# A change to a kernel

A Trainium2 kernel in raw Bass for eight cores. Each change is traced through the code before it is run; then its result is given, and at the end why.

## The inputs

From the reference program:

~~~python
kernel_name = 'mk_sandwich_d1_jaxref_1024_826f98'
def setup_inputs(seed: int = 0):
    np.random.seed(seed)
    _w = jnp.asarray
    def _L0_attn_setup():
        import math
        import jax, jax.numpy as jnp
        import numpy as np
        N_HEAD = 16
        STEP_DIM = 4
        def _make_mask(T):
            m = jnp.tril(jnp.ones((T, T), dtype=jnp.float32))
            cols = jnp.arange(T)
            keep_col = cols % STEP_DIM != STEP_DIM - 1
            return m * keep_col[None, :].astype(jnp.float32)
        key = jax.random.key(seed)
        ks = jax.random.split(key, 9)
        B, T, C = (2, 2048, 1024)
        s = 1.0 / math.sqrt(C)
        return {'x': jax.random.normal(ks[0], (B, T, C), dtype=jnp.float32), 'Wq': jax.random.normal(ks[1], (C, C), dtype=jnp.float32) * s, 'bq': jnp.zeros((C,), dtype=jnp.float32), 'Wk': jax.random.normal(ks[2], (C, C), dtype=jnp.float32) * s, 'bk': jnp.zeros((C,), dtype=jnp.float32), 'Wv': jax.random.normal(ks[3], (C, C), dtype=jnp.float32) * s, 'bv': jnp.zeros((C,), dtype=jnp.float32), 'Wp': jax.random.normal(ks[4], (C, C), dtype=jnp.float32) * s, 'bp': jnp.zeros((C,), dtype=jnp.float32)}
    _L0_attn_in = _L0_attn_setup()
    def _L0_ffn_setup():
        import jax, jax.numpy as jnp
        import numpy as np
        NUM_OPS, B, T, D = (8, 8, 512, 1024)
        key = jax.random.key(seed)
        k1, k2, k3, k4 = jax.random.split(key, 4)
        x = jax.random.normal(k1, (B, T, D), dtype=jnp.float32)
        W = jax.random.normal(k2, (NUM_OPS, D, D), dtype=jnp.float32) * 0.02
        b = jnp.zeros((NUM_OPS, D), dtype=jnp.float32)
        logits = 0.001 * jax.random.normal(k3, (NUM_OPS,), dtype=jnp.float32)
        u = jax.random.uniform(k4, (NUM_OPS,), dtype=jnp.float32, minval=1e-06, maxval=1.0 - 1e-06)
        return {'x': x, 'W': W, 'b': b, 'logits': logits, 'u': u}
    _L0_ffn_in = _L0_ffn_setup()
    _d = {
        "L0_attn_x": _L0_attn_in["x"],
        "L0_attn_Wq": _L0_attn_in["Wq"],
        "L0_attn_bq": _L0_attn_in["bq"],
        "L0_attn_Wk": _L0_attn_in["Wk"],
        "L0_attn_bk": _L0_attn_in["bk"],
        "L0_attn_Wv": _L0_attn_in["Wv"],
        "L0_attn_bv": _L0_attn_in["bv"],
        "L0_attn_Wp": _L0_attn_in["Wp"],
        "L0_attn_bp": _L0_attn_in["bp"],
        "L0_ffn_W": _L0_ffn_in["W"],
        "L0_ffn_b": _L0_ffn_in["b"],
        "L0_ffn_logits": _L0_ffn_in["logits"],
        "L0_ffn_u": _L0_ffn_in["u"],
    }
    _x0 = _d["L0_attn_x"]
    _d["L0_attn_x"] = jax.random.normal(jax.random.fold_in(jax.random.key(seed), 1), (4, 4096, 1024), dtype=_x0.dtype)
    del _x0
    return _d
~~~

## The kernel

This version passes the check below. Parts that the changes do not touch are left out, as marked.

~~~python
import numpy as np
import ml_dtypes
import concourse.bass as bass
import concourse.mybir as mybir
from concourse.bass_utils import run_bass_kernel_spmd
from concourse.bass_core_rust import IndirectOffsetOnAxis
F32 = mybir.dt.float32
BF16 = mybir.dt.bfloat16
I32 = mybir.dt.int32
AF = mybir.ActivationFunctionType
ALU = mybir.AluOpType
AX = mybir.AxisListType
B, T, C, H, D = 4, 4096, 1024, 16, 64
# ... lines 14 to 20 left out
BAND = 86
# ... lines 22 to 26 left out
        key = 128 * j + np.arange(128)
# ... lines 28 to 31 left out
def steps_of(t):
    full = [[(c, 512, 0)] for c in range(6 * t)]
    diag = []
    for js in DIAG:
        off, parts = 0, []
# ... lines 37 to 41 left out
STEPS = []
# ... lines 43 to 48 left out
NP = len(STEPS) // 2
# ... lines 50 to 108 left out
def turned_units(u):
    return (*u, 0), (*u, 1)
# ... lines 111 to 113 left out
    return next((j for j in range(i - 1, -1, -1) if bank(j) == bank(i)), None)
# ... lines 115 to 125 left out
TILES = token_tiles()
# ... lines 127 to 132 left out
def token_order(text):
    out, i = [], 0
    text = "".join(text)
    while i < len(text):
        j = i + 1
        while j < len(text) and text[j].isdigit():
            j += 1
        out += [text[i]] * int(text[i + 1:j] or 1)
        i = j
    return out
def pe_queue():
    lead = [("turnin", u[1]) if u[0] == "T" else ("unit", (u, 0, slots(u))) for u in lead_units()]
    fills = pieces(singles(second_half())) + [x for n in range(1, 4) for x in pieces(proj_units(n))] + pieces(post_units())
    keys = {
        "fill": iter(lead + fills),
        "small": iter([("unit", (u, 0, 1)) for u in
                       [("N", "Q", 0, 1), ("C", 0, 1)] + [u for n in range(1, 4) for u in norm_units(n)]]),
        "token": iter([("turn", ("T", i)) for i in range(10, 40)]),
# ... lines 151 to 161 stand in the diff
        if kind == "unit" and part[1] == 0:
            out += part[0][1:] if part[0][0] == "P" else part[:1]
        if kind == "turn":
            halves = turned_units(part)
            out += halves if bank(len(out)) == 0 else halves[::-1]
    return out
def keys_in_turn():
    turn = {e: {} for e in ("dve", "act", "pool", "sp")}
    def job(engine, kind, *keys):
        turn[engine].setdefault(kind, []).extend(keys)
# ... lines 172 to 182 left out
        else:
            job("dve", "zadd" if u[0] == "O" else "fadd", u[1:])
    for _, kind, part in PE_Q:
# ... lines 186 to 192 stand in the diff
    job("dve", "ones", 0)
    for kind in ("stats", "apply"):
        job("dve", kind, *range(40))
    for kind in ("zstat", "x1", "xstat", "ln3"):
        job("dve", kind, *range(12))
    for kind in ("fstat", "final", "finish"):
        job("dve", kind, *range(10))
    for kind in ("zinv", "ynorm"):
        job("dve", kind, *range(32))
    for kind in ("tailz", "tailx"):
# ... lines 203 to 209 left out
    for kind in ("rstd", "feature"):
        turn["act"][kind] = list(range(10)) + turn["act"].get(kind, [])
    job("act", "exp", *range(2 * NP))
    for kind in ("tailzroot", "tailln", "tailcopy"):
        job("act", kind, *TAIL[2:])
    for kind in ("tailfroot", "tailout"):
# ... lines 216 to 220 left out
    for kind in ("wp", "wf"):
# ... lines 222 to 224 left out
    for kind in ("zroot", "x1root"):
# ... lines 226 to 228 left out
    job("sp", "consts", 0, 1, 2)
    job("sp", "token", *range(40))
    for kind in ("bcol", "brow", "biases"):
        job("sp", kind, 0)
    job("sp", "resid", *range(14))
    job("sp", "residx", 14, 15)
    job("sp", "store", *range(10))
    job("sp", "tailstore", *TAIL)
    return turn
NAMES = {
    "dve": {"f": "fixed", "s": "stats", "a": "apply", "q": "square", "n": "norm", "e": "evict", "l": "select",
            "b": "bound", "c": "cmax", "g": "negc", "z": "zinv", "o": "ynorm", "O": "ones",
            "d": "zadd", "t": "zstat", "x": "x1", "X": "xstat", "L": "ln3", "F": "fadd", "S": "fstat",
            "i": "final", "h": "finish", "T": "tailfs", "A": "tailz", "I": "tailx", "D": "tailadd",
            "r": "feature", "u": "turned", "y": "yturned", "C": "tailcopy", "Y": "ylast"},
    "act": {"w": "warm", "r": "rstd", "f": "feature", "e": "evict", "g": "gumbel", "c": "croot", "x": "exp",
            "t": "tailfroot", "a": "tailout", "i": "tailzroot", "l": "tailln",
            "u": "turned", "y": "yturned", "C": "tailcopy", "Y": "ylast"},
    "pool": {"l": "load", "r": "rstd", "m": "mask", "w": "wp", "f": "wf", "z": "zroot", "x": "x1root", "b": "bf",
             "o": "froot", "i": "biasrow", "t": "tailadd"},
    "sp": {"c": "consts", "t": "token", "i": "biases", "r": "resid", "s": "store", "l": "bcol", "w": "brow",
# ... lines 250 to 281 stand in the diff
TAKEN += [("U", s) for s in range(12)] + [("Y", k) for k in range(31)]
TAKERS = dict(zip(TAKEN, token_order(TAKEN_BY)))
def in_order(engine, turn):
    names, keys = NAMES[engine], {kind: iter(found) for kind, found in turn.items()}
    return [(i, names[c], next(keys[names[c]])) for i, c in enumerate(token_order(ORDER[engine]))]
TURN = keys_in_turn()
DVE_Q, ACT_Q, POOL_Q, SP_Q = [in_order(e, TURN[e]) for e in ("dve", "act", "pool", "sp")]
def numbers(queue, *kinds):
    out = {}
    for _, kind, key in queue:
        if kind in kinds:
# ... lines 293 to 298 stand in the diff
EVD_N = numbers(DVE_Q, "evict")
EVA_N = numbers(ACT_Q, "evict")
TURNED = {letter: (numbers(DVE_Q, kind), numbers(ACT_Q, kind))
          for letter, kind in (("T", "feature"), ("U", "turned"), ("Y", "yturned"))}
# ... lines 303 to 308 left out
BOUND_N = {}
for _, _kind, _key in DVE_Q:
# ... lines 311 to 315 left out
def build_nc():
# ... lines 317 to 355 left out
    Ksb = sb("Ksb", [128, 8, 8, 384], BF16)
# ... lines 357 to 361 left out
    Pr = sb("Pr", [128, 4, 2, 512], BF16)
# ... lines 363 to 374 left out
    half = sb("half", [128, 1], F32)
# ... lines 376 to 393 left out
    fmQ = over("fmQ", [128, 8, 512], BF16, "Ksb", 6 * 6144)
    xs_lead = xs_in + [over(f"xq{i}", [128, C], F32, "QY", 8192 + 4096 * i) for i in range(6)] + [over("xz", [128, C], F32, "Yp")]
    tok = [over(f"tok{i}", [128, C], BF16, "Ksb", 6 * 6144 + 8192 + 2048 * i) for i in range(2)]
# ... lines 397 to 412 left out
    ln3sT = [over(f"ln3sT{j}", [128, 8, 128], BF16, "QY", o) for j, o in enumerate((20480, 22528, 6144))] + [ln3T[0]]
# ... lines 414 to 416 left out
        return s % 4 if s < 14 else s - 10
    sps = [nc.alloc_psum_tensor(f"sps{i}", [128, 2, 512], F32) for i in range(2)]
# ... lines 419 to 425 stand in the diff
    s_tok = [sem(f"s_tok{i}") for i in range(3)]
    s_turnin = sem("s_turnin")
    s_turned = {letter: (sem(f"s_{name}d"), sem(f"s_{name}a"))
                for letter, name in (("T", "feat"), ("U", "rows"), ("Y", "yrow"))}
    s_cbf = sem("s_cbf")
    s_const = sem("s_const")
# ... lines 432 to 447 left out
    s_var = sem("s_var")
    s_rlead = sem("s_rlead")
# ... lines 450 to 455 stand in the diff
    s_norm = sem("s_norm")
    s_bnd = sem("s_bnd")
# ... lines 458 to 462 left out
    s_exp = sem("s_exp")
# ... lines 464 to 513 left out
    def evicted(u):
        if u[0] in "KQV":
            return (s_eva, EVA_N[u]) if u in EVA_N else (s_evd, EVD_N[u])
        if u[0] in "TUY":
            by = int(u[1] in TURNED[u[0]][1])
            return s_turned[u[0]][by], TURNED[u[0]][by][u[1]]
        if u[0] == "N":
            return s_norm, NORM_N[u]
# ... lines 522 to 527 stand in the diff
            engine.wait_ge(s_unit, max(UNIT_N["Q", row // 512 - 1, e] for e in range(8)))
        if what == "kv" and row >= 768:
            g = row // 384 - 2
            engine.wait_ge(s_unit, max(UNIT_N[u] for u in [("K", g, e) for e in range(8)] +
                                       [("V", g, sc, h) for sc in range(3) for h in range(2)]))
    def fm_view(i):
        _, _, slot, col = TILES[i]
# ... lines 535 to 542 stand in the diff
        return flat[:, :, 0:128 * blocks].rearrange("p a (c f) -> p a c f", f=128)
    def turned_place(u):
        if u[0] == "T":
            whole = fm_view(u[1])
        elif u[0] == "U":
            whole = ln3T[u[1] % 2][:]
        else:
            whole = QY[:, u[1] // 8, u[1] % 8, :].rearrange("p (b f) -> p b f", b=4)
        return whole.rearrange("p c (a f) -> p a c f", a=2)
    def turn_bank(i):
        return sps[i % 2][:, (i // 2) % 2, :].bitcast(BF16).rearrange("p (c f) -> p c f", c=8)
    def tensor_engine():
        PE = nc.tensor
        def wait_turned(letter, keys):
            for by in range(2):
                done = [TURNED[letter][by][i] for i in keys if i in TURNED[letter][by]]
                if done:
                    PE.wait_ge(s_turned[letter][by], max(done))
        def turnin(i):
            PE.wait_ge(s_apply, i + 1)
            if i >= 4:
                wait_turned("T", [i - 4])
            for c in range(8):
                mm = PE.transpose(turn_bank(i)[:, c, :], tok[i % 2][:, 128 * c:128 * c + 128], cbf[:, 160:288])
            mm.then_inc(s_turnin, 1)
        def bank_free(n):
            if bank_before(n - 1) is not None:
                free_sem, free_n = evicted(UNITS[bank_before(n - 1)])
                PE.wait_ge(free_sem, free_n)
        met = set()
        def inputs_ready(u):
            if u[0] in "KV" and ("KV", u[1]) not in met:
                met.add(("KV", u[1]))
                wait_turned("T", range(KV_TILE[u[1]], KV_TILE[u[1]] + 3))
            if u[0] == "Q" and ("Q", u[1]) not in met:
                met.add(("Q", u[1]))
                wait_turned("T", range(Q_TILE[u[1]], Q_TILE[u[1]] + 4))
            if u[0] == "O" and u[1] % 4 == 0 and u[2] == 0:
                wait_turned("Y", range(8 * (u[1] // 4), 8 * (u[1] // 4) + 8))
            if u[0] == "F" and u[2] == 0:
                wait_turned("U", [u[1]])
        def weights_ready(u):
            for r in range(2):
                if u[0] in "KQ" and u[1] == 0 and u[2] % 4 == 0:
                    PE.wait_ge(s_w["wk" if u[0] == "K" else "wq", u[2] // 4, r], 16)
                if u[0] == "V" and u[1:3] == (0, 0):
                    PE.wait_ge(s_w["wv", u[3], r], 16)
        def operands(u, c):
            if u[0] == "K":
                _, g, e = u
# ... lines 593 to 595 left out
            if u[0] == "V":
                _, g, sc, eh = u
                return fm[g % 2][:, c, 128 * sc:128 * sc + 128], wvb[:, c, 512 * eh:512 * eh + 512]
            _, s, eh = u
# ... lines 600 to 607 left out
        def pair(part):
# ... lines 609 to 615 left out
            for j in range(j0, j1):
# ... lines 617 to 623 left out
                if j < 8:
                    half_product(a, c, 0, True)
                    mm = half_product(b, c, 1, True)
                    if j == 7:
                        mm.then_inc(s_pairhalf, 1)
# ... lines 629 to 631 left out
            if j1 == 16:
                done_a.then_inc(s_unit, 1)
                done_b.then_inc(s_unit, 1)
        def unit(part):
# ... lines 636 to 639 left out
            ps = pj[bank(n - 1)]
            bank_free(n)
            if u[0] in "KQV":
                inputs_ready(u)
                weights_ready(u)
                for c in range(8):
                    lhs, rhs = operands(u, c)
                    w = 384 if u[0] == "K" else 512
                    mm = PE.matmul(ps[:, 0:w], lhs, rhs, start=(c == 0), stop=(c == 7))
            elif u[0] == "N":
                w = 384 if u[1] == "K" else 512
                PE.wait_ge(s_sq, SQ_N[u])
                for j in range(4):
                    mm = PE.matmul(ps[32 * j:32 * j + 32, 0:w], cbf[:, 0:32], ksq[:, w * j:w * j + w],
                                   start=True, stop=True, tile_position=(0, 32 * j))
            else:
                _, n0, h = u
                a, b = 4 * h, 4 * h + 4
                PE.wait_ge(s_bnd, BOUND_N[n0, h] + 3)
                mm = PE.matmul(ps[:, a:b], cbf[:, 32:160], prodm[:, a:b], start=True, stop=True)
            mm.then_inc(s_unit, 1)
        def turn(u):
            kind, i = u
            if kind == "T":
                rows, blocks = tok[i % 2], 8
                PE.wait_ge(s_apply, i + 1)
            elif kind == "U":
                rows, blocks = ln3, 8
                PE.wait_ge(s_ln3, i + 1)
# ... lines 669 to 697 stand in the diff
            needed = [(*u, x) for u in (("K", 2 * t), ("K", 2 * t + 1), ("Q", t)) for x in range(e, e + 4)]
            for numbers_of, ev_sem in ((EVA_N, s_eva), (EVD_N, s_evd)):
                done = [numbers_of[u] for u in needed if u in numbers_of]
                if done:
                    PE.wait_ge(ev_sem, max(done))
        def pv_ready(s):
            k, parts = STEPS[s]
            t, hp = k // 8, k % 8
            if k == 0:
                for c, _, _ in parts:
                    PE.wait_ge(s_evd, EVD_N["V", c // 3, c % 3, 0])
            if s == 0:
                for i in range(LEAD - 4, LEAD):
                    if bank(i) > 1:
                        ev_sem, ev_n = evicted(UNITS[i])
                        PE.wait_ge(ev_sem, ev_n)
            if s == 2 * FIRST[k]:
                if k and hp % 4 == 0:
                    PE.wait_ge(s_evd, max(EVD_N["V", g, sc, hp // 4] for g in (2 * t, 2 * t + 1) for sc in range(3)))
                if t == 3 and hp == 0:
# ... lines 718 to 722 left out
            else:
                PE.wait_ge(s_exp, s + 1)
        def pv(s, part):
            k, parts = STEPS[s]
            hp = k % 8
# ... lines 728 to 734 left out
            for i, (c, w, off) in enumerate(parts):
                for b in range(0, w, 128):
                    m = min(128, w - b)
                    first = begins and part != 1 and i == 0 and b == 0
                    for low, high, hd in rows:
                        h, at = 2 * hp + hd, 512 * hd + 65 * (b // 128)
                        mm = PE.matmul(yab[0:m, at:at + 65],
# ... lines 742 to 745 left out
            mm.then_inc(s_pv if part > 0 else s_pvhalf, 1)
        def tail_begin(s):
            if s == 12:
                PE.wait_ge(s_brow, 96)
                wait_turned("Y", range(24, 31))
            if s < 14:
                PE.wait_ge(s_exp, 2 * NP - 13 + s)
# ... lines 753 to 767 left out
        def y_last():
            PE.wait_ge(s_ynorm, 32)
            for b in range(4):
                mm = PE.transpose(flip_view(yab[:].rearrange("p (a f) -> p a f", a=2), 2)[:, b // 2, b % 2, :],
                                  Yp[:, 3, 128 * b:128 * b + 128], cbf[:, 160:288])
            mm.then_inc(s_yflip, 1)
        def tail_turn(s):
            PE.wait_ge(s_tln, s - 11)
            for c in range(8):
                mm = PE.transpose(flip_view(tail_ps[s - 10], 4)[:, c // 4, c % 4, :],
                                  ln3s[s % 2][:, 128 * c:128 * c + 128], cbf[:, 160:288])
            mm.then_inc(s_tflip, 1)
        def tail_f(s):
            if s == 10:
                PE.wait_ge(s_brow, 96)
                PE.wait_ge(s_fadd, FADD_N[9, 1])
                wait_turned("U", [11])
                wait_turned("Y", range(24, 31))
            if s == 11:
                PE.wait_ge(s_tdone, 2)
            if s < 12:
                wait_turned("U", [s])
# ... lines 790 to 793 left out
            for eh in range(2):
                bank = tail_ps[s - 10][:, eh, :]
                PE.matmul(bank, bsel[:], brow[:, 1, 512 * eh:512 * eh + 512], start=True, stop=False)
                for c in range(8):
                    mm = PE.matmul(bank, turned[:, c, :], wfb[:, c, 512 * eh:512 * eh + 512],
                                   start=False, stop=(c == 7))
                mm.then_inc(s_ft, 1)
        PE.wait_ge(s_cbf, 16)
        for _, kind, key in PE_Q:
# ... lines 803 to 805 left out
                turnin(key)
            elif kind == "qk":
# ... lines 808 to 814 stand in the diff
            elif kind == "tailt":
                tail_turn(key)
# ... lines 817 to 822 left out
    def vector_engine():
        V = nc.vector
# ... lines 825 to 834 left out
        def apply(i):
            st = lnst[:, i % 2, :]
            if i < 10:
                V.wait_ge(s_rlead, i + 1)
# ... lines 839 to 845 stand in the diff
                            op0=ALU.subtract, op1=ALU.mult).then_inc(s_apply, 1)
        def evict(u):
            ps = pj[bank(UNIT_N[u] - 1)]
# ... lines 849 to 855 stand in the diff
                if u == ("V", 0, 0, 0):
                    V.wait_ge(s_bv, 16)
                dst = Vsb[:, 3 * g + sc, :].rearrange("p (h c) -> p h c", c=65)[:, 8 * eh:8 * eh + 8, 0:64]
                V.tensor_tensor(out=dst, in0=ps[:].rearrange("p (h c) -> p h c", c=64),
                                in1=bvb[:, 512 * eh:512 * eh + 512].rearrange("p (h c) -> p h c", c=64),
                                op=ALU.add).then_inc(s_evd, 1)
            elif u[0] == "K":
                _, g, e = u
                V.tensor_scalar(out=Ksb[:, g, e, :], in0=ps[:, 0:384], scalar1=bkc[:, e:e + 1], scalar2=None,
                                op0=ALU.add).then_inc(s_evd, 1)
            else:
                _, t, e = u
                V.tensor_scalar(out=QY[:, t, e, :], in0=ps[:], scalar1=bqc[:, e:e + 1], scalar2=None,
                                op0=ALU.add).then_inc(s_evd, 1)
        def square(u):
            _, what, n, half = u
            for numbers_of, ev_sem in ((EVA_N, s_eva), (EVD_N, s_evd)):
                done = [numbers_of[what, n, e] for e in range(4 * half, 4 * half + 4) if (what, n, e) in numbers_of]
                if done:
                    V.wait_ge(ev_sem, max(done))
            if SQ_N[u] > 1:
                V.wait_ge(s_unit, UNIT_N[SQUARES[SQ_N[u] - 2]])
            if what == "K":
                src = Ksb[:, n, 4 * half:4 * half + 4, :].rearrange("p e f -> p (e f)")
                V.tensor_tensor(out=ksq[:, 0:1536], in0=src, in1=src, op=ALU.mult).then_inc(s_sq, 1)
            else:
                src = QY[:, n, 4 * half:4 * half + 4, :].rearrange("p e f -> p (e f)")
                V.tensor_tensor(out=ksq[:], in0=src, in1=src, op=ALU.mult).then_inc(s_sq, 1)
        def norm(u):
            _, what, n, half = u
            ps = pj[bank(UNIT_N[u] - 1)]
            V.wait_ge(s_unit, UNIT_N[u])
            if what == "K":
                V.reduce_max(out=nkm[:, half, n:n + 1], in_=ps[:, 0:384], axis=AX.X).then_inc(s_norm, 1)
            else:
                V.reduce_max(out=nqm[:, half:half + 1], in_=ps[:], axis=AX.X).then_inc(s_norm, 1)
        def bound(key):
            n, h = key
            done = BOUND_N[key]
            V.wait_ge(s_norm, max(NORM_N["N", w, m, h] for w, m in (("K", 2 * n), ("K", 2 * n + 1), ("Q", n))))
            V.reduce_max(out=dgt[:, h:h + 1], in_=nkm[:, h, 0:2 * n + 2], axis=AX.X).then_inc(s_bnd, 1)
            V.wait_ge(s_bnd, done + 1)
            V.tensor_tensor(out=dgt[:, 2 + h:3 + h], in0=dgt[:, h:h + 1], in1=nqm[:, h:h + 1], op=ALU.mult).then_inc(s_bnd, 1)
            V.wait_ge(s_bnd, done + 2)
            V.tensor_scalar(out=prodm[:, 4 * h:4 * h + 4], in0=cfs[:, 16 + 4 * h:20 + 4 * h],
                            scalar1=dgt[:, 2 + h:3 + h], scalar2=None, op0=ALU.mult).then_inc(s_bnd, 1)
        def cmax(key):
            n, which = key
            a, b = 4 * which, 4 * which + 4
            V.wait_ge(s_unit, UNIT_N["C", n, which])
# ... lines 906 to 933 left out
        def sums(k):
            return yab[:].rearrange("p (h f) -> p h f", h=2)[:, :, 0:260].rearrange("p h (b c) -> p h b c", c=65)
        def zinv(k):
            V.wait_ge(s_pv, 2 * LAST[k] + 2)
            V.reciprocal(out=zi[:, k % 2, :].rearrange("p (h b) -> p h b", h=2),
                         in_=sums(k)[:, :, :, 64]).then_inc(s_zinv, 1)
# ... lines 940 to 946 stand in the diff
                                     in1=zi[:, k % 2, 4 * hd:4 * hd + 4].unsqueeze(2).broadcast_to([128, 4, 64]),
                                     op=ALU.mult)
            op.then_inc(s_ynorm, 1)
        def zadd(key):
# ... lines 951 to 954 left out
            V.wait_ge(s_unit, UNIT_N[u])
# ... lines 956 to 958 left out
            V.tensor_tensor(out=zf[:, 512 * eh:512 * eh + 512], in0=pj[bank(UNIT_N[u] - 1)][:],
# ... lines 960 to 980 left out
            V.bn_aggr(out=xt[:, 12:14], in_=xt[:, 0:12]).then_inc(s_xstat, 1)
        def layer3(s):
# ... lines 983 to 989 stand in the diff
            s, eh = key
            u = ("F", s, eh)
            if u == ("F", 0, 0):
                V.wait_ge(s_bf, 16)
            V.wait_ge(s_unit, UNIT_N[u])
            if s > 0:
                V.wait_ge(s_fin, 2 * s - 1)
            V.tensor_tensor(out=ff[:, 512 * eh:512 * eh + 512], in0=pj[bank(UNIT_N[u] - 1)][:],
# ... lines 998 to 1017 left out
        def tail_z(s):
            j = s - 10
            for eh in range(2):
                V.wait_ge(s_ot, 2 * (s - 12) + eh + 1)
                V.bn_stats(out=tst[:, j, 6 * eh:6 * eh + 6], in_=tail_ps[j][:, eh, :]).then_inc(s_tzbn, 1)
            V.wait_ge(s_tzbn, 2 * j - 2)
            V.bn_aggr(out=tst[:, j, 12:14], in_=tst[:, j, 0:12]).then_inc(s_tzst, 1)
        def tail_x(s):
# ... lines 1026 to 1029 left out
            V.scalar_tensor_tensor(out=x, in0=tail_ps[j], scalar=st[:, 15:16], in1=x,
# ... lines 1031 to 1040 left out
        def tail_fs(s):
            j = s - 10
            for eh in range(2):
                V.wait_ge(s_ft, 2 * j + eh + 1)
                V.bn_stats(out=tst[:, j, 32 + 6 * eh:38 + 6 * eh], in_=tail_ps[j][:, eh, :]).then_inc(s_tfbn, 1)
# ... lines 1046 to 1052 left out
                                in1=tmp[s - 10][:, 512 * eh:512 * eh + 512], op=ALU.add).then_inc(s_tadd15, 1)
        def turned(u):
            if u[0] == "U" and u[1] >= 2:
# ... lines 1056 to 1063 stand in the diff
        def y_last():
            V.wait_ge(s_yflip, 1)
            V.tensor_copy(out=QY[:, 3, 7, 0:256].rearrange("p (b f) -> p b f", b=2),
                          in_=flip_view(yab[:].rearrange("p (a f) -> p a f", a=2), 2)[:, 0]).then_inc(s_ylast, 1)
        for _, kind, key in DVE_Q:
# ... lines 1069 to 1077 left out
            elif kind == "select":
                V.wait_ge(s_const, 48)
# ... lines 1080 to 1126 left out
            elif kind == "turned":
                turned(("U", key))
            elif kind == "yturned":
                turned(("Y", key))
# ... lines 1131 to 1136 left out
    def scalar_engine():
        A = nc.scalar
        def rstd(i):
# ... lines 1140 to 1144 left out
            A.activation(out=st[:, 15:16], in_=st[:, 14:15], func=AF.Exp, scale=-0.5).then_inc(s_rlead, 1)
        def feature(i):
            if i >= 10:
                return turned(("T", i))
            A.wait_ge(s_turnin, i + 1)
            A.activation(out=fm_view(i), in_=turn_bank(i), func=AF.Copy).then_inc(s_turned["T"][1], 1)
        def turned(u):
            if u[0] == "U" and u[1] >= 2:
# ... lines 1153 to 1160 stand in the diff
            A.activation(out=ln3sT[s - 12][:, 4:8, :], in_=flip_view(tail_ps[s - 10], 4)[:, 1],
                         func=AF.Copy).then_inc(s_tcopy[1], 1)
        def y_last():
            A.wait_ge(s_yflip, 1)
            A.activation(out=QY[:, 3, 7, 256:512].rearrange("p (b f) -> p b f", b=2),
                         in_=flip_view(yab[:].rearrange("p (a f) -> p a f", a=2), 2)[:, 1],
                         func=AF.Copy).then_inc(s_ylast, 1)
        def evict(u):
            ps = pj[bank(UNIT_N[u] - 1)]
# ... lines 1170 to 1176 stand in the diff
                A.activation(out=Ksb[:, g, e, :], in_=ps[:, 0:384], func=AF.Identity,
                             bias=bkc[:, e:e + 1], scale=1.0).then_inc(s_eva, 1)
            else:
                _, t, e = u
                A.activation(out=QY[:, t, e, :], in_=ps[:], func=AF.Identity,
                             bias=bqc[:, e:e + 1], scale=1.0).then_inc(s_eva, 1)
        def croot(key):
# ... lines 1184 to 1187 left out
            A.activation(out=cc[:, a:b], in_=cc[:, a:b], func=AF.Exp, scale=0.5, bias=cst[:, 1:2]).then_inc(s_croot, 1)
        def exp(s):
            k, parts = STEPS[s]
            wide = sum(w for _, w, _ in parts)
            if s == 2 * FIRST[k] and k % 4 == 0:
                A.wait_ge(s_negc, NEGC_N[k // 8, k % 8 // 4])
# ... lines 1194 to 1200 stand in the diff
            A.wait_ge(s_tzst, s - 11)
            A.activation(out=st[:, 14:15], in_=st[:, 13:14], func=AF.Ln, bias=cst[:, 0:1],
                         scale=1.0).then_inc(s_tzlog, 1)
            A.wait_ge(s_tzlog, s - 11)
            A.activation(out=st[:, 15:16], in_=st[:, 14:15], func=AF.Exp, scale=-0.5).then_inc(s_tzroot, 1)
        def tail_ln(s):
# ... lines 1207 to 1211 left out
            A.activation(out=st[:, 31:32], in_=st[:, 30:31], func=AF.Exp, scale=-0.5).then_inc(s_txroot, 1)
# ... lines 1213 to 1220 left out
        def tail_froot(s):
# ... lines 1222 to 1226 left out
            A.activation(out=st[:, 47:48], in_=st[:, 46:47], func=AF.Exp, scale=-0.5).then_inc(s_tfroot, 1)
# ... lines 1228 to 1245 left out
        for _, kind, key in ACT_Q:
# ... lines 1247 to 1281 left out
    def pool_engine():
# ... lines 1283 to 1292 left out
        def root(st, done):
# ... lines 1294 to 1297 left out
            G.tensor_tensor(out=st[:, 15:16], in0=st[:, 14:15], in1=half[:], op=ALU.pow).then_inc(done, 1)
# ... lines 1299 to 1310 left out
        def mask(s):
# ... lines 1312 to 1314 left out
            G.wait_ge(s_exp, s + 1)
            for c, w, off in parts:
                j = c - 6 * (k // 8)
                view = Pr[:, s % 4, :, off + w - BAND:off + w]
# ... lines 1319 to 1321 left out
        def bias_ground():
            G.wait_ge(s_unit, UNIT_N["O", 3, 1])
# ... lines 1324 to 1341 left out
        for _, kind, key in POOL_Q:
# ... lines 1343 to 1350 left out
            elif kind == "load":
                if key == 0:
                    G.memset(half[:], -0.5).then_inc(s_half, 1)
# ... lines 1354 to 1365 left out
            elif kind == "wp":
                G.wait_ge(s_unit, ALL_N["Q"])
                G.wait_ge(s_exp, 2 * BASE[2] + 25 + 9 * key)
                G.dma_start(out=wpb[:, key, :], in_=wp_d[128 * key:128 * key + 128, :]).then_inc(s_wp[key], 16)
            elif kind == "wf":
                G.wait_ge(s_sel, 8)
                G.wait_ge(s_unit, ALL_N["K"])
                G.wait_ge(s_exp, 2 * BASE[3] - 31 + 5 * key)
# ... lines 1374 to 1376 left out
            else:
                G.wait_ge(s_unit, ALL_N["V"])
                G.wait_ge(s_exp, 2 * BASE[3] + 31)
                G.indirect_dma_start(out=bfb[:], out_offset=None, in_=bf_d,
                                     in_offset=IndirectOffsetOnAxis(gidx[:, 0:1], 0)).then_inc(s_bf, 16)
    def sync_engine():
        S = nc.sync
        def token(i):
            what, row, _, _ = TILES[i]
# ... lines 1386 to 1397 left out
        for _, kind, key in SP_Q:
# ... lines 1399 to 1405 left out
            elif kind == "consts":
                S.dma_start(out=lub[:], in_=lu_d[0].partition_broadcast(128)).then_inc(s_lu, 16)
                S.dma_start(out=cfs[:], in_=cf_c).then_inc(s_const, 16)
                S.dma_start(out=bqc[:], in_=bq_d).then_inc(s_const, 16)
                S.dma_start(out=bkc[:], in_=bk_d).then_inc(s_const, 16)
            elif kind == "bcol":
                S.wait_ge(s_unit, UNIT_N["O", 3, 1])
# ... lines 1413 to 1420 left out
            elif kind == "biases":
                S.wait_ge(s_unit, ALL_N["V"])
                S.dma_start(out=bpb[:], in_=bp_d[0].partition_broadcast(128)).then_inc(s_bp, 16)
            elif kind == "resid":
                if key < 4:
                    S.wait_ge(s_unit, max(ALL_N.values()))
                    S.wait_ge(s_exp, 2 * BASE[3] + 5 + 6 * key)
# ... lines 1428 to 1430 left out
            elif kind == "residx":
                S.wait_ge(s_unit, UNIT_N["O", 7, 1])
                S.wait_ge(s_exp, 2 * BASE[3] + 61)
# ... lines 1434 to 1485 left out
    for core in range(8):
# ... lines 1487 to 1498 left out
    for core in range(8):
# ... lines 1500 to 1502 left out
~~~

## The check

Each version is built for the chip and then run in the instruction-level simulator with its race detector on. The run must end, and the outputs must be finite and agree with the reference within bounds. A version can fail by a data race, a semaphore race, a deadlock, NaN or inf, wrong values, a read of memory that it has not written, or a refusal by the build. The simulator fills memory that was never written with NaN and refuses most reads of bytes that still belong to an earlier tile.

## Change 1, to the kernel above

~~~diff
--- before.py
+++ after.py
@@ -151,11 +151,15 @@
         "row": iter([("turn", ("U", s)) for s in range(12)]),
         "y": iter([("turn", ("Y", k)) for k in range(31)]),
         "qk": iter([("qk", s) for s in range(2 * NP)]),
-        "pv": iter([("pv", (s, j)) for s in range(2 * NP) for j in (2,)]),
+        "pv": iter([("pv", (s, j)) for s in range(2 * NP) for j in ((0, 1) if s + 3 < 2 * NP else (2,))]),
         "end": iter(end_stream()),
     }
     names = {"f": "fill", "n": "small", "t": "token", "u": "row", "y": "y", "q": "qk", "p": "pv", "e": "end"}
-    return [(i, *next(keys[names[c]])) for i, c in enumerate(token_order(ORDER["pe"]))]
+    queue = []
+    for i, c in enumerate(token_order(ORDER["pe"])):
+        kind, key = next(keys[names[c.lower()]])
+        queue.append((i, "scoreturn" if c.isupper() else kind, key))
+    return queue
 def units_of(queue):
     out = []
     for _, kind, part in queue:
@@ -186,7 +190,7 @@
         if kind == "unit" and part[2] == slots(part[0]):
             for u in part_units(part[0]):
                 after_unit(u)
-        if kind == "turn":
+        if kind in ("turn", "scoreturn"):
             job(taker(part), {"T": "feature", "U": "turned", "Y": "yturned"}[part[0]], part[1])
     job("dve", "fixed", 0)
     job("dve", "select", 0)
@@ -250,32 +254,39 @@
            "a": "tailstore", "e": "residx"},
 }
 ORDER = {
-    "pe": ("f40qqf12nqqpptqqpnqptqqtpqpptpqqtqppypqyqptqqtqp4tqypqypqtqpf4qqf4qptqf4pf4qpppyqnqppyqppqf4qpf4pppy"
-           "yf8t4f24nf32tttf20qqf4nf8nnf4qf4qqnpqpf4qpf4qqpppf4qpf4qqpptpqqnqpqtpppqpntqpqypqf4qqf4qpppf4qqf4qp4"
-           "yqpnqpqf4qqf4qp4f4qqf4qppqptpqpqtpqpqtpqqptpqqyqppqyppqpf4qpf4qqppf4qf4qqppf4qf4qqppnppyqpqpf4qqf4qp"
-           "pqpf4qqf4qpf4qpf4qp4yqpf4qqf4qpqppptqqpptqpqptqpqpyqpqpf4pf4pf8yqqnf8nnf4qf4qqnqf8ppf4qpf4qqp4f4qpf4"
-           "qqpptqpqpnqpqtpqqpnqtpqf4qqf4p4yqpqf4qqf4qp4f4qqf4qppqpnpqpf4qqf4qppqf4qqf4p4yqpqf4qpfffqfqpppqffqfp"
-           "pqfpqfpqfpqffqpqnpqfffqfqpfpppfqpfqpfqpqpyqpqf4qqffppqfppqfqpqpfffqfqpfqffqp4fqpqpyqpfffqfqpfqfpqfpq"
-           "fpqppqffqffqpfqfppqffqpppqypqpffqfqfpfqfpqfpqfpqppqffqfpqfqpffqfqfpppnqffqppqfppqfpqfpqffqfqpppnqpnq"
-           "pyqpnqpqf4qqf4qpppffqfpqfpqfpqfpqfpqfpqppqypqpf4qqffppfqfpqpqfqfpqfpqfqfpqfpppqfpqfpqpnqpqpqpyqpqnp"
-           "f4qqf4qppqppqpqpqpqpqqpqf4qqf4pqppuppqpqypqpqpf4qqf4qppqppqpuqpqpqpf4qqf4qpqppuqqpqpf4qqf4pfqfp4ffqp"
-           "fqpfqpfqpfqpqpuqpqpqpyqpqpf4qqfffqfpqpppuqpqqpf4qqffpfqfqp4yqpqpffqfqfppqfpqfpqfqfppqpqupqpqpqf4qqff"
-           "fqfp4qffqpfqpfqfqffqfp4yqpqpqupqpqpqf4qqffppqfppqfpqpqpffqfqfppqfpqfqfpqfpqpqffqfqfp4ffqpfqpfqpqpuqp"
-           "qpqpyqpqpf4qqfffqfpqpppuqpqpqf4qqffppqfpfqqpppqypqpqpf4qqffppqfpqfpqpqpuqpqpqpf4qqfffqfpqpppfqfqfpqf"
-           "pqfpqffqfqp4yqpqpqupqpqpqf4qqf4qp4fqfpqfpqfqfpqfpqfpqfpppupe19"),
-    "dve": ("fssaasasassaleaeeqeeneeqeneeqsneasqeaenseseaaeeessqeanabescesge6qeenbracszaograszosasazroaszosasaase"
-            "zsoaseqzonyzoezoyerarasrasseaseqene7rarassaeseqeenqbeecngqeeneeqrzaonsbacsgaysezoeqynezoerarasrzaoys"
-            "saseeqzoenyeezeoeeyeezoasrarasezoeeqynqbeecngqeene6qranObrcrzgoeeyeeqeeneezoeeyeeqeenzoeeyeezoeeyeez"
-            "oeeyeeqeeznobqeecngqyneezoeeyeeqzoddtnbycgxddXtLxzdodXutyLxXFFSuLihddtuxXFzFoLSihddtuxyXLFFSuihzoddt"
-            "yxXLFFSuihddtxzXoFFLSyiuhddtxXFFzLoSihddtuxyXLFFSuihzoddtyxXLFFSuihddtxXzoFFLSyiuhddtxXLFFSzuoihTYTA"
-            "IAAIIACITCTCTCTD"),
-    "act": ("wrrffrfrrrgefffeeererfrfrffeecx7cfxxxfxfxyxyxxxfxfxyxyxfxxxexfxexyx6eyefe4feecx7exxxex5fxcxfx4exxxe"
-            "x6ex4ex6fx5yxxxexxxexxxex6ex12fx7yxecx18cx89cx35cx162YtatialiiCllilCtaCtaCtata"),
-    "pool": ("l12r4m7rmmmrmrmmrm4rmrmmrmmmrmrrm8r7m4rrm4rm8rrrmmrm10rmmmrm9wwwm4wmwmmmwmmmwmwm10fmmf7zm4xzxzbxomim"
-             "mmzixozxmmmomzxom4zxozm4xozxmommmzxommmzmxozmxmmmot5"),
-    "sp": ("t10ccct30ir4slrwsrsrsrsreesrsrsrsrsra6"),
+    "pe": ("f40qqf9pfffnqqpptpqqnpptqpqptqpptqp4qpptqqypppqtp4qpyqptqpppqtppqppqyqf4pf4pqp4tppqtqpppyppqpyqfqfff"
+           "qpf4qpf8pqp4npppqyqpypppfffpf4pfppttTTyf24nf32TTTf24qnf8nnqf4qf4qqnpqppfpfffqpf4ppqppfffpfpqf4pqptpp"
+           "pqnppqpqtpqpqppnpptppqppqypqfpfffqf4qpppqpf4qf4pppqpf8qqpnppqypppfffpfpqqfpfffpqppptpqtpqtpqppqppptq"
+           "pqyppqppf4qpfpfpfpfppqf4pqpffpffpqpfffpfqf4qpnqfpqfffqpf4pppqyppf4qfpfffqp6fpqffpfqpf4pppqpqf8pqqtpq"
+           "pptqpppqptqppffppqfpYpfppffqfqfpppqffpffpqf8pqf4ppqppnpqpqypppqnnpqppfqfffpqfpfffpppnpqpqf4qpf4pqppp"
+           "qyqpppf4qpfqfffqp4f4qpf4pqppqptpqpnqqptp5npqtppqppypqpffpffpqqfppfffpqppf4qpfpfffqpppqfffqfpfpqfppqp"
+           "ppfqfqpppqnpppqpyppqpffpqffqfqppfppqffppqpppqpfpqpffqpfqpfpfqfpfqp4qpfqfffqpfppfpfpqppqppfqppqppypqp"
+           "pnqpqfpfpqfppfqppfpqffqpfppqpqpfpqfpfqpfqfffpqppfp4qppypqpfpqpfpfqpfqppfpqfpfqpfpqpppqpfqpfqpfpqpfpq"
+           "pfpffqfpppqppqpypppqfqpffpfqfppqppfqppfqppfppqpqpfqffpqfpqpfpfqppfpfppqqfffqpfpqpfpfpfppqppfpqppqppp"
+           "qypqpnppqpfqfpfppqfpqpfqfqppffpppqpqpnnpqyqp4npqppfqpffpqfqpfppfqffp4qqffpqpffqpfpqppfpqffpqp4qppffq"
+           "pffqffpfppqppfpqqypppffppqfppfqfqppfpfpfqpfqfpqfppfqqpfpfpqpfpfqpppqqpnppqqpyqp4nppqp4fqfpqfpfppqfqp"
+           "pffpqpfqpppqpppqpfpqpfqpppqfpfqqpfffpqpqppfpqppqppqppqquppqpppypppfqpfqffppqpffpqqfp4qppqpqpfppqqp4q"
+           "ppqupppqpfqppfffqqpf4qppupppqqppf4qf4qpqfpfppfppfppqppffqppfqpppqpfqUppqppyqppfqffpqfpfppqfqfppfppqp"
+           "ppqppfqfUpfppqfqpfpfqpqffpqppqpfffqpfppfqp4fpqffqppqpppqpppqyqpppuqppqppfqpfqpfpqpfppqfpfpqfqfppqppq"
+           "pffpfqppfpqpfppqpqfqffqp5yppquppqpppqfpfqppfqppfpqpfpqpfpfqfqp5qfffqpfqfppqpfpqfpqpfpqpppqpppqfpqfpf"
+           "qpfffqqpfppfp4qpppuqpqppqppyqppfpfqpfqppfppqffqppfpqpfqp4qpuqppqpfpffqfqfpfqp5qpffpqqfqfpfppfppqfppq"
+           "fpqpfqppfqp4qpypqpqupppqppqppfpfqfpfqfqppffpqpfppqppqppfqppfffpqfppfqqfpfpqqpqp9yqupqqppfppqfffqpfff"
+           "pqpppqpfpqppqpfqfppqfpfqfpqppfpfpqfqppqppup4e19"),
+    "dve": ("fssaasasassalaeeeqneeqenqsnaseqansesaaeeeseeseqaneebecsasge5qeenrbacsazorgasrzsoasrazoarrszsoasearzo"
+            "syyaasezsqoenzoyezoraayeesqnrsaesae4seaearseeaqeenqbseecngqeeneseqranszboacraysseeqezonyeraraszgoray"
+            "seseqnazoeyeeseeezeorarresaezqoeenqbcnaqgseenzoeeyeeqarzonbrcryeeqzoeenye4zOoeeqygneezoeeyeezoeeye4z"
+            "oeeqynqbeezocnqyne4zogeeyeqddtnzobycxddXtLxddXzotyxXLFFuSLiddtxXFzFoLhSiddtyxXLFFhSguddzotixXFFLySuh"
+            "iddtxzXoFFLySuihddhtxXFFSLzoihddutyxXLFFuSddzotixXFFLhySuiddhtxFzoXFLSuihddtxXFFLuSzoiThYTAIAAICIACI"
+            "TCTCTTD"),
+    "act": ("wrrffrfrrrgffefe6reeerfrrfffecex6cfx5fyxxxyx5yxexxxfx4exexxyxxefe4fefefecx6exxex5fxxxcxxxexxexxxex4e"
+            "xxxfx6exxexxeexxxex15yxexxex4yx4cx8exxxex8cxexxxex101cx8ex32ux16cxxxux10ux105yx16YtaitailiCllCiCltaC"
+            "tatata"),
+    "pool": ("l12r4m6rmmmrmmrmmrm4rmmmrrmmmrmmmrmrm5r5mmrmmrrrmrm7rrmrm5rm6rm8rm16wm4wmmwmmw4mwmmmffmmmfmzfffxzff"
+             "m4xzxbom4zixozxim4ozxommmzmxozm4xozxom4zxom4zxozmxmmmot5"),
+    "sp": ("ct6cct34ir4slrsrsrsrseersrswrsrsrsara5"),
 }
-TAKEN_BY = ("ad7adddaadaddaad5adadadaaddadadaaddadadadadadadadadadadadad31adaada4ddadddadaaddadad17a5dad4addad16")
+TAKEN_BY = ("dddadadaada6ddadad4adaaddaaddaaadaadaddadadadadadaaddaaadadadadaaddadad19adaddad4adaadadadadddad7ada"
+            "ad8aaaddad6aad16a")
 PE_Q = pe_queue()
 UNITS = units_of(PE_Q)
 TAKEN = [u for u in UNITS if u[0] in "KQ"] + [("T", i) for i in range(10, 40)]
@@ -293,6 +304,11 @@
             out[key] = len(out) + 1
     return out
 UNIT_N = {u: i + 1 for i, u in enumerate(UNITS)}
+PLACES = [(kind, key) for _, kind, key in PE_Q if kind in ("qk", "scoreturn")]
+PLACE = {entry: i for i, entry in enumerate(PLACES)}
+SCORETURNS = [key for kind, key in PLACES if kind == "scoreturn"]
+SCORETURN_N = {u: i + 1 for i, u in enumerate(SCORETURNS)}
+assert PLACES[-2:] == [("qk", 2 * NP - 2), ("qk", 2 * NP - 1)]
 ALL_N = {letter: max(n for u, n in UNIT_N.items() if u[0] == letter) for letter in "KQVN"}
 PAIRS = [part[0] for _, kind, part in PE_Q if kind == "unit" and part[1] == 0 and part[0][0] == "P"]
 PAIR_N = {u: i + 1 for i, u in enumerate(PAIRS)}
@@ -419,7 +435,9 @@
     yab = nc.alloc_psum_tensor("yab", [128, 1024], F32)
     pjs = nc.alloc_psum_tensor("pj", [128, 2, 512], F32)
     pj = [pjs[:, i, :] for i in range(2)] + [yab[:, 512 * i:512 * i + 512] for i in range(2)]
-    tail_ps = [pjs[:], pjs[:], sps[0][:], sps[1][:], yab[:].rearrange("p (a f) -> p a f", a=2), pjs[:]]
+    def score_place(entry):
+        return sps[PLACE[entry] % 2]
+    tail_ps = [pjs[:], pjs[:], score_place(("qk", 2 * NP - 2))[:], score_place(("qk", 2 * NP - 1))[:], yab[:].rearrange("p (a f) -> p a f", a=2), pjs[:]]
     def sem(name):
         return nc.alloc_semaphore(name=name)
     s_lead = [sem(f"s_lead{i}") for i in range(10)]
@@ -450,6 +468,7 @@
     s_rstd = sem("s_rstd")
     s_apply = sem("s_apply")
     s_unit = sem("s_unit")
+    s_scoreturn = sem("s_scoreturn")
     s_evd = sem("s_evd")
     s_eva = sem("s_eva")
     s_sq = sem("s_sq")
@@ -522,6 +541,10 @@
         if u[0] == "C":
             return s_cmax, CMAX_N[u[1:]]
         return (s_zadd, ZADD_N[u[1:]]) if u[0] == "O" else (s_fadd, FADD_N[u[1:]])
+    def turn_done(u):
+        if u in SCORETURN_N:
+            return s_scoreturn, SCORETURN_N[u]
+        return s_unit, max(UNIT_N[half] for half in turned_units(u))
     def feature_free(engine, i):
         what, row, _, _ = TILES[i]
         if what == "q" and row >= 512:
@@ -535,8 +558,9 @@
         return fm[slot][:, :, col:col + 128]
     def x_of(i):
         return xs_lead[i] if i < 10 else xs_in[i % 3]
-    def turned_view(blocks):
-        flat = pjs[:].rearrange("p a f -> p (a f)").bitcast(BF16).rearrange("p (a f) -> p a f", a=2)
+    def turned_view(u, blocks):
+        banks = score_place(("scoreturn", u)) if u in SCORETURN_N else pjs
+        flat = banks[:].rearrange("p a f -> p (a f)").bitcast(BF16).rearrange("p (a f) -> p a f", a=2)
         return flat[:, :, 0:64 * blocks].rearrange("p a (c f) -> p a c f", f=64)
     def flip_view(banks, blocks):
         flat = banks.rearrange("p a f -> p (a f)").bitcast(BF16).rearrange("p (a f) -> p a f", a=2)
@@ -669,29 +693,46 @@
             else:
                 rows, blocks = Yp[:, i % 4, :], 4
                 PE.wait_ge(s_ynorm, i + 1)
-            for half in turned_units(u):
-                bank_free(UNIT_N[half])
-            view = turned_view(blocks)
+            if u in SCORETURN_N:
+                place_free(("scoreturn", u))
+            else:
+                for half in turned_units(u):
+                    bank_free(UNIT_N[half])
+            view = turned_view(u, blocks)
             done = [None, None]
             for c in range(blocks):
                 for h in range(2):
                     low = 64 * h
                     done[h] = PE.transpose(view[:, h, c, :], rows[low:low + 64, 128 * c:128 * c + 128],
                                            cbf[low:low + 64, 160 + low:224 + low], tile_position=(low, 0))
-            for half in done:
-                half.then_inc(s_unit, 1)
+            if u in SCORETURN_N:
+                done[1].then_inc(s_scoreturn, 1)
+            else:
+                for half in done:
+                    half.then_inc(s_unit, 1)
+        def place_free(entry):
+            if PLACE[entry] < 2:
+                if entry[0] == "scoreturn":
+                    wait_turned("T", range(10))
+                return
+            kind, key = PLACES[PLACE[entry] - 2]
+            if kind == "qk":
+                PE.wait_ge(s_exp, key + 1)
+            else:
+                free_sem, free_n = evicted((*key, 0))
+                PE.wait_ge(free_sem, free_n)
         def qk(s):
             k, parts = STEPS[s]
             t, hp = k // 8, k % 8
             if s == 2 * FIRST[k] and hp % 4 == 0:
                 qk_ready(t, hp)
-            if s >= 2:
-                PE.wait_ge(s_exp, s - 1)
+            place_free(("qk", s))
+            ps = score_place(("qk", s))
             for c, w, off in parts:
                 g, kc = c // 3, 128 * (c % 3)
-                PE.matmul(sps[s % 2][:, 0, off:off + w], Ksb[0:64, g, hp, kc:kc + 128],
+                PE.matmul(ps[:, 0, off:off + w], Ksb[0:64, g, hp, kc:kc + 128],
                           QY[0:64, t, hp, 0:w], start=True, stop=True, tile_position=(0, 0))
-                mm = PE.matmul(sps[s % 2][:, 1, off:off + w], Ksb[64:128, g, hp, kc:kc + 128],
+                mm = PE.matmul(ps[:, 1, off:off + w], Ksb[64:128, g, hp, kc:kc + 128],
                                QY[64:128, t, hp, 0:w], start=True, stop=True, tile_position=(64, 0))
             mm.then_inc(s_qk, 1)
         def qk_ready(t, e):
@@ -808,7 +849,7 @@
                 qk(key)
             elif kind == "pv":
                 pv(*key)
-            elif kind == "turn":
+            elif kind in ("turn", "scoreturn"):
                 turn(key)
             elif kind == "ylast":
                 y_last()
@@ -839,7 +880,7 @@
             else:
                 V.wait_ge(s_rstd, i - 9)
             if i >= 12:
-                V.wait_ge(s_unit, max(UNIT_N["T", i - 2, h] for h in range(2)))
+                V.wait_ge(*turn_done(("T", i - 2)))
             elif i >= 2:
                 V.wait_ge(s_turnin, i - 1)
             V.tensor_scalar(out=tok[i % 2][:], in0=x_of(i)[:], scalar1=st[:, 12:13], scalar2=st[:, 15:16],
@@ -849,7 +890,9 @@
             if u[0] == "V" and u[1] >= 6:
                 V.wait_ge(s_apply, 40)
             if u[0] == "K" and u[1] >= 6:
-                V.wait_ge(s_unit, max(UNIT_N["Q", 3, 6], UNIT_N["Q", 3, 7], *[UNIT_N["T", i, h] for i in (38, 39) for h in range(2)]))
+                V.wait_ge(s_unit, max(UNIT_N["Q", 3, 6], UNIT_N["Q", 3, 7]))
+                for i in (38, 39):
+                    V.wait_ge(*turn_done(("T", i)))
             V.wait_ge(s_unit, UNIT_N[u])
             if u[0] == "V":
                 _, g, sc, eh = u
@@ -940,7 +983,7 @@
         def ynorm(k):
             V.wait_ge(s_zinv, k + 1)
             if k >= 4:
-                V.wait_ge(s_unit, max(UNIT_N["Y", k - 4, h] for h in range(2)))
+                V.wait_ge(*turn_done(("Y", k - 4)))
             for hd in range(2):
                 op = V.tensor_tensor(out=Yp[:, k % 4, :].rearrange("p (b h d) -> p h b d", h=2, d=64)[:, hd],
                                      in0=sums(k)[:, hd, :, 0:64],
@@ -983,7 +1026,7 @@
             xt = xst[:, s % 2, :]
             V.wait_ge(s_xroot, s + 1)
             if s > 0:
-                V.wait_ge(s_unit, max(UNIT_N["U", s - 1, h] for h in range(2)))
+                V.wait_ge(*turn_done(("U", s - 1)))
             V.tensor_scalar(out=ln3[:], in0=xr[s % 4][:], scalar1=xt[:, 12:13], scalar2=xt[:, 15:16],
                             op0=ALU.subtract, op1=ALU.mult).then_inc(s_ln3, 1)
         def fadd(key):
@@ -1056,8 +1099,8 @@
                 V.wait_ge(s_unit, UNIT_N["F", u[1] - 2, 1])
             if u[0] == "T":
                 feature_free(V, u[1])
-            V.wait_ge(s_unit, max(UNIT_N[half] for half in turned_units(u)))
-            V.tensor_copy(out=turned_place(u), in_=turned_view(4 if u[0] == "Y" else 8)).then_inc(s_turned[u[0]][0], 1)
+            V.wait_ge(*turn_done(u))
+            V.tensor_copy(out=turned_place(u), in_=turned_view(u, 4 if u[0] == "Y" else 8)).then_inc(s_turned[u[0]][0], 1)
         def tail_copy(s):
             V.wait_ge(s_tflip, s - 11)
             V.tensor_copy(out=ln3sT[s - 12][:, 0:4, :], in_=flip_view(tail_ps[s - 10], 4)[:, 0]).then_inc(s_tcopy[0], 1)
@@ -1153,8 +1196,8 @@
                 A.wait_ge(s_unit, UNIT_N["F", u[1] - 2, 1])
             if u[0] == "T":
                 feature_free(A, u[1])
-            A.wait_ge(s_unit, max(UNIT_N[half] for half in turned_units(u)))
-            A.activation(out=turned_place(u), in_=turned_view(4 if u[0] == "Y" else 8),
+            A.wait_ge(*turn_done(u))
+            A.activation(out=turned_place(u), in_=turned_view(u, 4 if u[0] == "Y" else 8),
                          func=AF.Copy).then_inc(s_turned[u[0]][1], 1)
         def tail_copy(s):
             A.wait_ge(s_tflip, s - 11)
@@ -1170,7 +1213,9 @@
             if u == ("K", 0, 0):
                 A.wait_ge(s_const, 48)
             if u[0] == "K" and u[1] >= 6:
-                A.wait_ge(s_unit, max(UNIT_N["Q", 3, 6], UNIT_N["Q", 3, 7], *[UNIT_N["T", i, h] for i in (38, 39) for h in range(2)]))
+                A.wait_ge(s_unit, max(UNIT_N["Q", 3, 6], UNIT_N["Q", 3, 7]))
+                for i in (38, 39):
+                    A.wait_ge(*turn_done(("T", i)))
             A.wait_ge(s_unit, UNIT_N[u])
             if u[0] == "K":
                 _, g, e = u
@@ -1194,7 +1239,7 @@
             A.wait_ge(s_qk, s + 1)
             if s >= 4:
                 A.wait_ge(s_pv, s - 3)
-            A.activation(out=Pr[:, s % 4, :, 0:wide], in_=sps[s % 2][:, :, 0:wide], func=AF.Exp,
+            A.activation(out=Pr[:, s % 4, :, 0:wide], in_=score_place(("qk", s))[:, :, 0:wide], func=AF.Exp,
                          bias=negc[:, k:k + 1], scale=0.125).then_inc(s_exp, 1)
         def tail_zroot(s):
             st = tst[:, s - 10, :]
~~~

### Trace

1. The hunks, in order.
- `pe_queue`: `pv` keys become `(s,0),(s,1)` while `s+3 < 2*NP`, and `(s,2)` for the last three steps. Upper-case letters become kind `scoreturn`.
- `keys_in_turn`: a scoreturn still gives the taker a job.
- `ORDER` and `TAKEN_BY`: all five queues are reordered.
- `PLACES`, `PLACE`, `SCORETURNS`, `SCORETURN_N`: one numbering of qk and scoreturn entries.
- `score_place`, `tail_ps`: sps is picked by place parity.
- `s_scoreturn`, `turn_done`, `turned_view(u, blocks)`: the turn's semaphore and banks.
- `turn`, `place_free`, `qk`, and the main loop on PE.
- Vector: apply, evict, ynorm, layer3 and turned wait through `turn_done`. Scalar: turned and evict change likewise; exp now reads through `score_place`.

2. Numbering. `units_of` tests `kind == "turn"`, so a scoreturn adds no `UNITS` entry and consumes no pj bank or `s_unit` count. Any remaining `UNIT_N["T", i, h]` for a scoreturn would be a KeyError. Every printed one (apply, both evicts, ynorm, layer3, both turned) now goes through `turn_done`. The key tested is `("T", i)`, which is the form stored from `("turn", ("T", i))`. This closes for the printed lines.

3. First places. `turn_bank` uses all four sps banks for the ten lead turns. A scoreturn at place 0 or 1 waits for `wait_turned("T", range(10))`. A qk there returns at once, but `qk_ready(0, 0)` has waited for evictions of K0, K1 and Q0, whose matmuls followed their features. Three tiles, three tiles and four tiles make the ten. Closed.

4. A middle place. Place P waits for place P-2, which has the same parity: for a qk, `s_exp >= key+1`; for a scoreturn, `evicted((*key, 0))`, which yields `s_turned[letter][by]` with the taker's own number. Both readers are waited for before the overwrite. `exp(s)` reads `score_place(("qk", s))`, the place that qk wrote. Closed.

5. Two row tiles in a scoreturn. `view[:, h, c, :]` gives half h its own 2 KiB bank: 1024 bf16 per half, and at most 64*8 = 512 of them used. Row tile 0 writes bank 0 and row tile 64 writes bank 1, so no bank has two row tiles. Only `done[1]` increments. Does that cover `done[0]`? The Trainium skill's TensorE page states that matmuls end in program order and that one increment on the last is sound. Closed. The output is bf16 in 64-element aligned runs, so transpose pairs land whole.

6. The end. The assert makes the last two places the last two qk entries. `tail_ps[2]` and `tail_ps[3]` follow them. `tail_begin(12)` waits for `s_exp >= 2*NP-1`, which is exp of step 2*NP-2; s = 13 waits for 2*NP. Closed.

7. pv halves. `mm.then_inc(s_pv if part > 0 else s_pvhalf, 1)` keeps one `s_pv` per step, so `zinv`'s `2*LAST[k]+2` and exp's `s-3` still count. `first` excludes part 1, so a started sum is not cleared. How rows are divided, and what waits part 1 takes against part 0 in the same yab bank, lies in omitted lines 728 to 734. The part argument was already handled there and `s_pvhalf` already exists. Left open.

8. SP order. `ct6cct34` gives 3 consts and 40 tokens. The r's are 4+4+2+3+1 = 14, the s's 1+4+2+3 = 10, the a's 1+5 = 6. Keys match. `brow` moves behind the seventh store, and resid 13 behind the first tailstore. PE's `tail_f(10)` waits for `s_brow >= 96`; stores 0 to 6 need only earlier steps. No cycle is visible in the printed lines.

9. DVE order of `final` (i) and `finish` (h). The old string always has i then h before the next i, sometimes with a letter between (`iuh`). The new string reads: `FFuSLi` (i0), `FzFoLhSi` (h0, i1), `FFhSg...ti` (h1, i2), `FFLySuh` (h2), next line `i` (i3), then `ddtxzXoFFLySuihddht`. After i3 come the fadds of step 4, fstat 4, then i, h, h. Keys are handed out per kind, so these are i4, h3, h4. Final 4 now runs before finish 3.

10. Does a count depend on that order? `fadd` says `V.wait_ge(s_fin, 2 * s - 1)`, a fixed formula and not a number taken from the queue. For s = 1 it needs 1, for s = 2 it needs 3. So `s_fin` rises by two per step, and the ff buffer is free after the first of the two. The natural reading is one increment by `final` and one by `finish`. The bodies are in omitted lines 998 to 1017.

11. Running that count: i0 1, h0 2, i1 3, h1 4, i2 5, h2 6, i3 7, i4 8, h3 9, h4 10. `fadd(4)` waits for 7 and gets it from i3. `fadd(5)` waits for 9, which comes after i4. The waits printed on DVE still hold. A reader of step 3's finished row would wait for 2*3+2 = 8. That value now comes from i4, while h3 has yet to execute.

12. Who is that reader? SP `store` of step 3, whose wait is in omitted lines. If it waits for `2*i+2` on `s_fin`, its DMA reads the row while finish 3 writes it, and no edge orders them. If instead `final(4)` waits for finish 3 through the same semaphore (8), DVE stops at 7 with h3 behind it. If a single scratch row passes from final to finish, final 4 overwrites row 3's data and the values are wrong. Only if the store's wait is numbered from the queue, or `final` makes both increments, does the inversion do no harm.

13. Other inversions on DVE: i5 h5; i6, h6, i7, h7; i8 h8; i9 h9. Each h precedes the next i. The fadds before h0, h1, h2 and h6 need only the odd count and are safe. So the inversion happens once, at steps 3 and 4.

14. Weighing. The score-bank turns, the riskiest new mechanism, close through `place_free` and `turn_done`. The pv halves rest on unseen but previously written code. The reorder of final 4 before finish 3 breaks the old alternation. The most direct consequence is store 3 passing at 8 too early, a data race on the output row; a DVE hang or wrong rows are lesser alternatives. The forecast is a data race, with real doubt because the deciding bodies are omitted.

Verdict before the run: it fails with a data race (chance of passing: 42 in 100).

### Result

The version failed with a data race.

~~~text
RaceCondition: Single-core race (core 0)
READ(bkc_60) without proper synchronization with prior op WRITE(bkc_60) that updates s_const to 48, but this READ only waited on s_const >= 0. The prior op is SDMA packets on HWDGE queue of SP (qSPDynamicHW) engines 0,1,2,3,4,5,6,7,8,9,10,11,12,13,14,15 (#10 on engine 0).
Prior Instruction I-17774 :  SP DMACopy out=[dt.float32@bkc_60_set:[[8, 128], [1, 8]]] in=[dt.float32@bk_set:[[8, 128], [1, 8]]] queue=qSPDynamicHW mode=Copy oob_is_err=True cce_op=AluOpType.bypass single_packet=False ant_dge_precooked=True  update:S[s_const]+=16
Current Instruction I-15484 : ACT Activation out=[dt.bfloat16@Ksb_43_set+1152:[[24576, 128], [1, 384]]] in=[dt.float32@yab_set+512:[[1024, 128], [1, 384]], dt.float32@bkc_60_set+3:[[8, 128], [1, 1]], 1, 0] func=ActivationFunctionType.Identity  update:S[s_eva]++1
~~~

## Trying a fix

The message pairs SP's DMA write of `bkc`, which brings `s_const` to 48, with an ACT eviction that reads `bkc` at element 3 after waiting only for 0. Its output offset 1152 is 3 * 384, so the unit is `("K", 0, 3)`. ACT's `evict` waits for 48 only if `u == ("K", 0, 0)`. The old `TAKEN_BY` began `ad7`, giving ACT that unit. The new string begins `ddda`, so DVE takes the first three and ACT's first eviction is the fourth, with no wait. A repair can tie the wait to the engine's first eviction, whichever unit that is: `EVA_N[u] == 1`. This keeps the new division of work. DVE needs no such change: its order puts `select`, which waits for 48, before its first `evict`, and it takes every V eviction.

~~~diff
--- before.py
+++ after.py
@@ -1211,5 +1211,5 @@
         def evict(u):
             ps = pj[bank(UNIT_N[u] - 1)]
-            if u == ("K", 0, 0):
+            if EVA_N[u] == 1:
                 A.wait_ge(s_const, 48)
             if u[0] == "K" and u[1] >= 6:
~~~

`EVA_N` numbers ACT's evictions in queue order, so the wait for 48 now precedes every bias read there, of `bkc` and of `bqc`. SP issues the constants without any dependence on an eviction in the printed lines, so no cycle is likely. The remaining risk is a second fault hidden behind this early one, above all `final` 4 running before `finish` 3 while `s_fin` may be awaited by formula in a left-out store. Chance of passing: 72 in 100.

The patched version passed the check.

The run confirms that tying the wait to ACT's first eviction removes the race; the patched version was not run on a chip. The patch cures the fault and keeps the new division of work. The order added is one wait before a read that needs it, so no part of the change is given up. The forecast's second fault, a guess at a left-out store, did not show. DVE's evictions rely on `select` standing ahead of them in `ORDER`.

## Why change 1 failed

The rule comes from the Trainium skill's DMA page: only the full completion count shows that the data landed. A read is safe when its engine has executed that wait, or has waited on something that comes after another engine's wait for that count. Another engine's wait alone, with no such link, does not hold the reader back. Here the Scalar engine had neither before its first eviction. Before the change, ACT's own wait at its first eviction stood ahead of all its later ones, because the named unit and the first eviction were the same. A chip is exposed too, since nothing orders the read behind the DMA; whether it would read stale bytes is not run.

The trace in hindsight. Right outcome by a wrong cause. The trace blamed store 3 and the Vector engine's `final`/`finish` order. Step 1 listed `TAKEN_BY` among reorderings, and no later step asked which engine takes `("K", 0, 0)`.

Step 14 is false in "The most direct consequence is store 3 passing at 8 too early, a data race": the patched version keeps final 4 before finish 3 and ran clean. The recount in steps 9 and 13 holds, but steps 10 to 12 rested on a guess about left-out bodies. That run also settles step 7's open doubt about the pv halves, in the simulator.

To carry over. When a change reassigns work between engines, look for waits keyed to one particular unit, such as `if u == ("K", 0, 0)`, and check that each engine reading the data still executes such a wait before its first read, or is ordered by semaphores behind an engine that has executed it.
